# A change to a kernel

A Trainium2 kernel in Tile for eight cores. Each change is traced through the code before it is run; then its result is given, and at the end why.

## The inputs

From the reference program:

~~~python
kernel_name = 'mk_seq_postln_d1_jaxref_r4_c571bc'
~~~

The reference program's inputs, by name, type and shape, before any split over the cores:

~~~text
L0_attn_x: bfloat16 [2, 2048, 256]
L0_attn_w_qkv: bfloat16 [256, 16, 192]
L0_attn_b_qkv: bfloat16 [16, 192]
L0_attn_w_out: bfloat16 [16, 64, 256]
L0_attn_b_out: bfloat16 [256]
L0_ffn_w1_w: bfloat16 [1024, 256]
L0_ffn_w1_s: bfloat16 [1024]
L0_ffn_w2_w: bfloat16 [1024, 256]
L0_ffn_w2_s: bfloat16 [1024]
L0_ffn_h1_w: bfloat16 [1024, 1024]
L0_ffn_h1_s: bfloat16 [1024]
L0_ffn_h2_w: bfloat16 [1024, 1024]
L0_ffn_h2_s: bfloat16 [1024]
L0_ffn_w3_w: bfloat16 [256, 1024]
L0_ffn_w3_s: bfloat16 [256]
~~~

## The kernel

This version passes the check below.

~~~python
import collections
import contextlib
import math
import ml_dtypes
import numpy as np
import concourse.bass as bass
from concourse import mybir
from concourse.masks import make_identity
BF = mybir.dt.bfloat16
F32 = mybir.dt.float32
ACT = mybir.ActivationFunctionType
OP = mybir.AluOpType
PSUM = bass.MemoryType.PSUM
G8 = [list(range(8))]
S, DM, H, DH = 2048, 256, 16, 64
QT = 512
NC = S // QT
LIM = 30.0
QSCALE = 1.0 / math.sqrt(192.0)
EPS = 1e-5
def input_shard_spec():
    return {
        "L0_ffn_w1_w": (("core_a", "core_b", "hbm"), None),
        "L0_ffn_w2_w": (("core_a", "core_b", "hbm"), None),
        "L0_ffn_h1_w": (("core_a", "core_b", "hbm"), None),
        "L0_ffn_h2_w": (("core_a", "core_b", "hbm"), None),
        "L0_ffn_w3_w": (None, ("core_a", "core_b", "hbm")),
    }
GROUPS = ((0, 4), (4, 8), (12, 8), (20, 2))
def _bf(a):
    return np.asarray(a, dtype=np.float32).astype(ml_dtypes.bfloat16)
def _rope_tables():
    inv = 1.0 / 10000.0 ** (np.arange(0, DH, 2, dtype=np.float64) / DH)
    fr = np.outer(inv, np.arange(S, dtype=np.float64))
    cos = np.tile(np.cos(fr), (4, 1))
    sin = np.tile(np.sin(fr), (4, 1))
    t = np.stack([cos, sin], axis=1).reshape(128, 2, NC, QT).transpose(0, 2, 1, 3)
    return _bf(np.ascontiguousarray(t))
def _slopes():
    start = 2.0 ** (-(2.0 ** (-(math.log2(H) - 3))))
    return np.array([start * start**i for i in range(H)], dtype=np.float64) * 8.0
def _alibi_rows():
    slopes = _slopes()
    pos = np.arange(S)
    lo, hi = (pos % 128).astype(np.float64), (pos // 128 * 128).astype(np.float64)
    one = np.ones(S)
    t = np.zeros((8, 8, 4, 2, S), dtype=np.float64)
    for core in range(8):
        for h in range(4):
            sl = slopes[4 * h + core % 4]
            s1 = float(_bf([sl])[0])
            s2 = float(_bf([sl - s1])[0])
            for j, s in enumerate((s1, s2)):
                t[core, 4 * j + 0, h] = [s * one, hi]
                t[core, 4 * j + 1, h] = [s * one, lo]
                t[core, 4 * j + 2, h] = [-hi, s * one]
                t[core, 4 * j + 3, h] = [-lo, s * one]
    return _bf(t)
def _rotation():
    t = np.zeros((128, 128))
    for m in range(128):
        t[m ^ 32, m] = 1.0 if m & 32 else -1.0
    return _bf(t)
def _decay_tables():
    slopes = _slopes()
    p = np.arange(128)
    ev = np.ones((8, 128, 16, 2), dtype=np.float64)
    fq = np.zeros((8, 128, 4), dtype=np.float64)
    for core in range(8):
        s2, s3 = slopes[8 + core % 4], slopes[12 + core % 4]
        for kb in range(16):
            if kb < 12:
                ev[core, :, kb, 0] = np.exp(s2 * (128 * (kb - 12) + p))
            ev[core, :, kb, 1] = np.exp(s3 * (128 * (kb - 12) + p) - 10.0)
        for i in range(4):
            fq[core, :, i] = np.exp(-s2 * (128 * i + p))
    fq = np.where(fq < 1e-37, 0.0, fq)
    ev = np.where(ev < 1e-37, 0.0, ev)
    return _bf(ev.reshape(8, 128, 32)), fq.astype(np.float32)
REACH = (1, 2, 5, 16)
assert all(
    math.exp(2 * LIM - s * (128 * r + 1)) / (1 - math.exp(-s)) < 2.0**-24
    for r, s in zip(REACH[:3], _slopes()[3:12:4])
)
def kernel(tc, ins, outs):
    nc = tc.nc
    out = outs[0]
    x, wqkv, bqkv = ins["L0_attn_x"], ins["L0_attn_w_qkv"], ins["L0_attn_b_qkv"]
    rope_d = nc.inline_tensor(_rope_tables(), name="ropetab")
    alibi_d = nc.inline_tensor(_alibi_rows(), name="alibitab")
    rot_d = nc.inline_tensor(_rotation(), name="rottab")
    ev_t, fq_t = _decay_tables()
    ev_d = nc.inline_tensor(ev_t, name="evtab")
    fq_d = nc.inline_tensor(fq_t, name="fqtab")
    P = tc.tile_pool
    stack = contextlib.ExitStack()
    cst = stack.enter_context(P(name="const", bufs=1))
    wk = stack.enter_context(P(name="work", bufs=2))
    attstack = contextlib.ExitStack()
    att = attstack.enter_context(P(name="att", bufs=1))
    att2 = attstack.enter_context(P(name="att2", bufs=2))
    pp = attstack.enter_context(P(name="probs", bufs=4))
    vps = attstack.enter_context(P(name="vps", bufs=1))
    w = xb = rope = QK = V = wqk = None
    xsrc = x[:].rearrange("b (c t p) d -> b c p t d", c=NC, p=128)
    def load_w():
        nonlocal w
        w = att.tile([128, 2, 4, 192], BF, name="w")
        wsrc = wqkv[:].rearrange("(k p) (h g) f -> g k p h f", p=128, g=4)
        for k in range(2):
            nc.sync.dma_start(out=w[:, k], in_=wsrc[bass.ds(group, 1), k].squeeze(0))
    def load_x(chunks=range(NC)):
        nonlocal xb, rope, QK, V, wqk
        if 0 in chunks:
            xb = [att.tile([128, 4, DM], BF, name=f"xb{c}") for c in range(NC)]
            rope = att.tile([128, NC, 2, QT], BF, name="rope")
            QK = att.tile([128, 2, NC, 2, QT], BF, name="QK")
        for c in chunks:
            nc.sync.dma_start(out=xb[c][:], in_=xsrc[bass.ds(batch, 1), c].squeeze(0))
            (nc.scalar if c < 2 else nc.gpsimd).dma_start(out=rope[:, c], in_=rope_d[:, c])
        if NC - 1 not in chunks:
            return
        V = att.tile([128, 16, 4, 65], BF, name="V")
        nc.gpsimd.memset(V[:, :, :, 64:65], 1.0)
        wqk = att.tile([128, 2, 4, 4, 32], BF, name="wqk")
    def load_wqk():
        for k in range(2):
            nc.vector.tensor_copy(wqk[:, k], w[:, k, :, 0:128].rearrange("p h (s d) -> p s h d", d=32))
    pid = nc.partition_id()
    batch, group = pid // 4, pid % 4
    load_x(range(1))
    load_w()
    bsrc = bqkv[:].rearrange("(h g) f -> g h f", g=4)[bass.ds(group, 1)].squeeze(0)
    bqk = cst.tile([4, 4, 32], BF, name="bqk")
    nc.scalar.dma_start(out=bqk[:], in_=bsrc[:, 0:128].rearrange("h (s d) -> s h d", d=32))
    bqn = cst.tile([4, 2, 64], BF, name="bqn")
    for a in range(2):
        nc.scalar.dma_start(
            out=bqn[2 * a : 2 * a + 2],
            in_=bsrc[:, 64 * a : 64 * a + 64].rearrange("(p j) e -> p j e", j=2),
        )
    bvr = cst.tile([2, 2, 64], BF, name="bvr")
    nc.scalar.dma_start(out=bvr[:], in_=bsrc[:, 128:192].rearrange("(p j) d -> p j d", j=2))
    ident = cst.tile([128, 128], BF, name="ident")
    make_identity(nc, ident[:])
    nones = att.tile([128, 2, 128], BF, name="nones")
    nc.gpsimd.memset(nones[:], 0.0)
    for h in range(4):
        nc.gpsimd.memset(nones[32 * h : 32 * h + 32, 0, 32 * h : 32 * h + 32], 7.125)
        nc.gpsimd.memset(nones[32 * h : 32 * h + 32, 1, 32 * h : 32 * h + 32], 0.037109375)
    warm = att.tile([128, 256], BF, name="warm")
    nc.vector.memset(warm[:], 0.0)
    nones64 = att.tile([128, 2, 128], BF, name="nones64")
    nc.gpsimd.memset(nones64[:], 0.0)
    for j in range(2):
        nc.gpsimd.memset(nones64[64 * j : 64 * j + 64, 0, 64 * j : 64 * j + 64], 7.125)
        nc.gpsimd.memset(nones64[64 * j : 64 * j + 64, 1, 64 * j : 64 * j + 64], 0.037109375)
    mask = att.tile([128, 128], BF, name="mask")
    nc.gpsimd.memset(mask[:], 0.0)
    nc.gpsimd.affine_select(
        mask[:], mask[:], pattern=[[1, 128]], base=0, channel_multiplier=-1, compare_op=OP.is_ge, fill=-30000.0
    )
    ones = cst.tile([128, 1], BF, name="ones")
    nc.gpsimd.memset(ones[:], 1.0)
    nhalf = cst.tile([128, 1], F32, name="nhalf")
    nc.gpsimd.memset(nhalf[:], -0.5)
    load_x(range(1, NC))
    rotm = att.tile([128, 128], BF, name="rotm")
    nc.scalar.dma_start(out=rotm[:], in_=rot_d[:])
    wn = att.tile([128, 2, 2, 2, 128], BF, name="wn")
    for k in range(2):
        nc.vector.tensor_copy(
            wn[:, k].rearrange("p a r (j e) -> p a r j e", j=2),
            w[:, k, :, 0:128].rearrange("p (r j) (a e) -> p a r j e", j=2, a=2),
        )
    load_wqk()
    AUG = att.tile([128, 2, 2, QT], BF, name="AUG")
    asrc = alibi_d[bass.ds(pid, 1)].squeeze(0).rearrange("r (p j) s t -> j r p s t", j=2)
    for j in range(2):
        for p in range(2):
            nc.sync.dma_start(out=AUG[64 * j : 64 * j + 8, p], in_=asrc[j, :, p, :, 0:QT])
    ev = att.tile([128, 16, 2], BF, name="ev")
    nc.sync.dma_start(out=ev[:].rearrange("p a h -> p (a h)"), in_=ev_d[bass.ds(pid, 1)].squeeze(0))
    fq = att.tile([128, 4], F32, name="fq")
    nc.sync.dma_start(out=fq[:], in_=fq_d[bass.ds(pid, 1)].squeeze(0))
    wsh = att.tile([128, 2560], BF, name="wsh")
    nc.gpsimd.dma_start(out=wsh[:, 0:256], in_=ins["L0_ffn_w1_w"][:])
    nc.gpsimd.dma_start(out=wsh[:, 256:512], in_=ins["L0_ffn_w2_w"][:])
    nc.gpsimd.dma_start(out=wsh[:, 512:1536], in_=ins["L0_ffn_h1_w"][:])
    nc.gpsimd.dma_start(out=wsh[:, 1536:2560], in_=ins["L0_ffn_h2_w"][:])
    w3sh = att.tile([128, 2, 128], BF, name="w3sh")
    nc.gpsimd.dma_start(out=w3sh[:], in_=ins["L0_ffn_w3_w"][:].rearrange("(a p) i -> p a i", p=128))
    s3 = cst.tile([128, DM], BF, name="s3")
    nc.gpsimd.dma_start(out=s3[:], in_=ins["L0_ffn_w3_s"][:].partition_broadcast(128))
    srow = cst.tile([32, 128], BF, name="srow")
    for i, n in enumerate(("w1", "w2", "h1", "h2")):
        nc.gpsimd.dma_start(out=srow[8 * i : 8 * i + 8], in_=ins[f"L0_ffn_{n}_s"][:].rearrange("(j p) -> j p", p=128))
    wo = cst.tile([128, 4, 2, DM], BF, name="wo")
    wosrc = ins["L0_attn_w_out"][:].rearrange("(p j g) d m -> j p d g m", p=2, j=2)
    for j in range(2):
        for p in range(2):
            nc.gpsimd.dma_start(out=wo[64 * j : 64 * j + 64, :, p], in_=wosrc[j, p])
    bo = cst.tile([128, DM], BF, name="bo")
    nc.gpsimd.dma_start(out=bo[:], in_=ins["L0_attn_b_out"][:].partition_broadcast(128))
    xo = cst.tile([128, NC, DM], BF, name="xo")
    osrc = x[:].rearrange("b (c s t) d -> b s t c d", c=NC, s=8)
    for b in range(2):
        nc.sync.dma_start(out=xo[64 * b : 64 * b + 64], in_=osrc[b, bass.ds(pid, 1)].squeeze(0))
    bnd = cst.tile([128, NC + 1], F32, name="bnd")
    alpha = cst.tile([128, NC + 1], F32, name="alpha")
    recvb = [cst.tile([128, 8, 2, 66 if c == 3 else 64], BF, name=f"rb{c}") for c in range(NC)]
    wT = att.tile([128, 22, 128], BF, name="wT")
    wAll = [cst.tile([128, 8, n, 128], BF, name=f"wAll{i}") for i, (_, n) in enumerate(GROUPS)]
    x1 = cst.tile([128, NC, DM], BF, name="x1")
    x1T = cst.tile([128, 2, 512], BF, name="x1T")
    hA = cst.tile([128, 8, 512], BF, name="hA")
    z = cst.tile([128, 8, 256], BF, name="z")
    bq = cst.tile([128, 4], F32, name="bq")
    bvT = cst.tile([128, 2], F32, name="bvT")
    bqN = cst.tile([128, 4], F32, name="bqN")
    scl = cst.tile([128, 32], F32, name="scl")
    csl = cst.tile([128, 16], F32, name="csl")
    psum = contextlib.ExitStack()
    psm = psum.enter_context(P(name="psm", bufs=2, space=PSUM))
    pss = psum.enter_context(P(name="pss", bufs=2, space=PSUM))
    pso = psum.enter_context(P(name="pso", bufs=1, space=PSUM))
    def f_bq():
        pt = psm.tile([128, 4], BF, name="misc")
        nc.tensor.transpose(pt[:], bqk[:].rearrange("s h d -> s (h d)"), ident[0:4, 0:4])
        nc.vector.tensor_scalar(bq[:, 0:2], pt[:, 0:2], QSCALE, None, op0=OP.mult)
        nc.vector.tensor_copy(bq[:, 2:4], pt[:, 2:4])
        pn = psm.tile([128, 4], BF, name="misc")
        nc.tensor.transpose(pn[:], bqn[:].rearrange("s j e -> s (j e)"), ident[0:4, 0:4])
        nc.vector.tensor_scalar(bqN[:, 0:2], pn[:, 0:2], QSCALE, None, op0=OP.mult)
        nc.vector.tensor_copy(bqN[:, 2:4], pn[:, 2:4])
        pv = psm.tile([128, 2], BF, name="misc")
        nc.tensor.transpose(pv[:], bvr[:].rearrange("p j d -> p (j d)"), ident[0:2, 0:2])
        nc.vector.tensor_copy(bvT[:], pv[:])
    def f_scl():
        pt = psm.tile([128, 32], BF, name="misc")
        nc.tensor.transpose(pt[:], srow[:], ident[0:32, 0:32])
        nc.vector.tensor_copy(scl[:], pt[:])
        nc.vector.tensor_scalar(csl[:, 0:8], scl[:, 0:8], 0.5, None, op0=OP.mult)
        nc.vector.tensor_tensor(csl[:, 8:16], csl[:, 0:8], scl[:, 8:16], op=OP.mult)
        nc.gpsimd.tensor_tensor(xo[:], xo[:], bo[:].unsqueeze(1).to_broadcast([128, NC, DM]), op=OP.add)
    xT, E, SQ, R, VP = {}, {}, {}, {}, {}
    def f_xT(c, eng=None):
        xT[c] = att2.tile([128, 2, QT], BF, name="xT")
        pt = psm.tile([128, 2, QT], BF, name="misc")
        for t in range(4):
            for k in range(2):
                nc.tensor.transpose(pt[:, k, 128 * t : 128 * t + 128], xb[c][:, t, 128 * k : 128 * k + 128], ident[:])
        if eng is nc.scalar:
            nc.scalar.copy(xT[c][:], pt[:])
        else:
            nc.vector.tensor_copy(xT[c][:], pt[:])
    def qk_mm(c, s, pq):
        for k in range(2):
            nc.tensor.matmul(pq, wqk[:, k, s].rearrange("p h d -> p (h d)"), xT[c][:, k], start=k == 0, stop=k == 1)
    def qk_evac(c, s, pq):
        if c not in E:
            E[c] = att2.tile([128, 4, QT], BF, name="E")
        nc.scalar.activation(E[c][:, s], pq, ACT.Identity, bias=bq[:, s : s + 1], scale=QSCALE if s < 2 else 1.0)
    def f_qk(c, s):
        pq = psm.tile([128, QT], F32, name="misc")
        qk_mm(c, s, pq[:])
        qk_evac(c, s, pq[:])
    def f_qk2(c, a):
        pq = pss.tile([128, 2, 512], F32, name="Sp")
        for f in (qk_mm, qk_evac):
            for b in range(2):
                f(c, 2 * a + b, pq[:, b])
    def f_sq(c, a, eng):
        if c not in SQ:
            SQ[c] = att.tile([128, 4, QT], BF, name="sq")
        d, e = SQ[c][:, 2 * a : 2 * a + 2], E[c][:, 2 * a : 2 * a + 2]
        if eng is nc.scalar:
            nc.scalar.activation(d, e, ACT.Square)
        else:
            eng.tensor_tensor(d, e, e, op=OP.mult)
    def guard(i, pn):
        nc.vector.reduce_max(bnd[:, i : i + 1], pn, axis=mybir.AxisListType.X)
        m = wk.tile([128, 1], F32, name="lim")
        nc.vector.tensor_scalar(m[:], bnd[:, i : i + 1], LIM, 1.0 / LIM, op0=OP.max, op1=OP.mult)
        nc.vector.reciprocal(alpha[:, i : i + 1], m[:])
    def f_norm(c):
        pn = psm.tile([128, QT], F32, name="misc")
        for s_ in range(4):
            nc.tensor.matmul(pn[:], nones[:, s_ // 2], SQ[c][:, s_], start=s_ == 0, stop=s_ == 3)
        guard(c + 1, pn[:])
    first = {}
    def c0_proj(a):
        pq = pss.tile([128, 2, 512], F32, name="Sp")
        for p in range(2):
            for k in range(2):
                nc.tensor.matmul(pq[:, p], wn[:, k, a, p], xT[0][:, k], start=k == 0, stop=k == 1)
        e = first["E", a] = hA[:, 2 * a : 2 * a + 2]
        for p in range(2):
            nc.scalar.activation(
                e[:, p], pq[:, p], ACT.Identity, bias=bqN[:, 2 * a + p : 2 * a + p + 1], scale=QSCALE if a == 0 else 1.0
            )
    def c0_cos(a, eng):
        e = first["E", a]
        t = first["cos", a] = hA[:, 4 + 2 * a : 6 + 2 * a]
        nc.vector.tensor_tensor(t, e, rope[:, 0, 0:1].to_broadcast([128, 2, QT]), op=OP.mult)
        if 0 not in SQ:
            SQ[0] = att.tile([128, 4, QT], BF, name="sq")
        eng.tensor_tensor(SQ[0][:, 2 * a : 2 * a + 2], e, e, op=OP.mult)
    def c0_rot(a):
        pr = pss.tile([128, 2, 512], F32, name="Sp")
        for p in range(2):
            nc.tensor.matmul(pr[:, p], rotm[:], first["E", a][:, p], start=True, stop=True)
        r = first["rot", a] = z[:, 4 * a : 4 * a + 4].rearrange("p (r b) t -> p r (b t)", r=2)
        nc.scalar.copy(r, pr[:])
    def c0_sin(a):
        r, t = first["rot", a], first["cos", a]
        nc.vector.tensor_tensor(r, r, rope[:, 0, 1:2].to_broadcast([128, 2, QT]), op=OP.mult)
        nc.vector.tensor_tensor(r, r, t, op=OP.add)
    def c0_norm(p):
        pn = psm.tile([128, QT], F32, name="misc")
        for a in range(2):
            nc.tensor.matmul(pn[:], nones64[:, a], SQ[0][:, 2 * a + p], start=a == 0, stop=a == 1)
        guard(p, pn[:])
        for a in (1, 0):
            nc.vector.tensor_scalar(
                QK[:, p, 0, a], first["rot", a][:, p], alpha[:, p : p + 1], None, op0=OP.mult
            )
    def f_trig(c, a):
        if c not in R:
            R[c] = att2.tile([128, 2, 2, QT], BF, name="R")
        e = E[c][:, 2 * a : 2 * a + 2]
        tcos = att2.tile([128, 2, QT], BF, name="tcos")
        tsin = att2.tile([128, 2, QT], BF, name="tsin")
        nc.vector.tensor_tensor(tcos[:], e, rope[:, c, 0:1].to_broadcast([128, 2, QT]), op=OP.mult)
        nc.vector.tensor_tensor(tsin[:], e, rope[:, c, 1:2].to_broadcast([128, 2, QT]), op=OP.mult)
        nc.vector.tensor_tensor(R[c][:, 0, a], tcos[:, 0], tsin[:, 1], op=OP.subtract)
        nc.vector.tensor_tensor(R[c][:, 1, a], tcos[:, 1], tsin[:, 0], op=OP.add)
    def f_scale(c, a):
        nc.vector.tensor_scalar(R[c][:, :, a], R[c][:, :, a], alpha[:, c + 1 : c + 2], None, op0=OP.mult)
    def f_move(c, sl=slice(0, 2), other=None):
        for h in range(4):
            p, j = h // 2, h % 2
            for half in range(2):
                lo = 64 * j + 32 * half
                eng = other if other and half else nc.sync
                eng.dma_start(out=QK[lo : lo + 32, p, c, sl], in_=R[c][32 * h : 32 * h + 32, half, sl])
    def f_rope(c, guarded=True):
        f_trig(c, 1)
        f_trig(c, 0)
        if guarded:
            f_norm(c)
        for a in (1, 0):
            if guarded:
                f_scale(c, a)
            f_move(c, slice(a, a + 1))
    def f_v(c, t2, eng=None):
        pv = psm.tile([128, 2, 4, 64], F32, name="misc")
        for i in range(2):
            t = 2 * t2 + i
            for k in range(2):
                nc.tensor.matmul(
                    pv[:, i], xT[c][:, k, 128 * t : 128 * t + 128], w[:, k, :, 128:192], start=k == 0, stop=k == 1
                )
        dst = V[:, 4 * c + 2 * t2 : 4 * c + 2 * t2 + 2, :, 0:64]
        if eng is nc.scalar:
            nc.scalar.copy(dst, pv[:])
        else:
            nc.vector.tensor_copy(dst, pv[:])
    def f_decay(c, g):
        if c not in VP:
            VP[c] = vps.tile([128, 4 * c + 4, 2, 65], BF, name=f"VP{c}")
        lo = 12 - 4 * c + 4 * g
        hs = slice(0 if g < c and c - g < 3 else 1, 2)
        n = hs.stop - hs.start
        nc.gpsimd.tensor_tensor(
            VP[c][:, 4 * g : 4 * g + 4, hs], V[:, 4 * g : 4 * g + 4, 2 + hs.start : 4],
            ev[:, lo : lo + 4, hs].unsqueeze(3).to_broadcast([128, 4, n, 65]), op=OP.mult,
        )
    def f_wtrans(g):
        m = min(4, 22 - 4 * g)
        pt = psm.tile([128, 4, 128], BF, name="misc")
        for i in range(m):
            j = 4 * g + i
            src = wsh[:, 128 * j : 128 * j + 128] if j < 20 else w3sh[:, j - 20]
            nc.tensor.transpose(pt[:, i], src, ident[:])
        if g < 5:
            nc.vector.tensor_copy(wT[:, 4 * g : 4 * g + m], pt[:, 0:m])
        else:
            nc.vector.tensor_tensor(
                wT[:, 20:22], pt[:, 0:2], s3[:].rearrange("p (a f) -> p a f", a=2), op=OP.mult
            )
    On, SB = {}, {}
    def f_otrans(c, hp):
        pt = psm.tile([128, QT], BF, name="misc")
        for i in range(4):
            nc.tensor.transpose(
                pt[:, 128 * i : 128 * i + 128],
                On[c][:, i, 2 * hp : 2 * hp + 2, :].rearrange("p h d -> p (h d)"),
                ident[:],
            )
        if c not in SB:
            SB[c] = att2.tile([128, 8, 2, 66 if c == 3 else 64], BF, name="sendb3" if c == 3 else "sendb")
        if c == 3 and hp == 0:
            nc.gpsimd.memset(SB[c][:, :, 0, 64:66], 0.0)
        if c == 3 and hp == 1:
            top = wk.tile([128, 1], F32, name="top")
            nc.vector.reduce_max(top[:], bnd[:], axis=mybir.AxisListType.X)
            nc.vector.tensor_scalar(
                SB[c][:, :, 1, 64:66], top[:].unsqueeze(2).to_broadcast([128, 8, 2]), LIM, None, op0=OP.is_gt
            )
        nc.vector.tensor_scalar(
            SB[c][:, :, hp, 0:64], pt[:].rearrange("p (s t) -> p s t", s=8), bvT[:, hp : hp + 1], None, op0=OP.add
        )
    def finish_head(c, h, O):
        if c not in On:
            On[c] = att2.tile([128, 4, 4, DH], BF, name="On")
        Ov = O[:, 0:260].rearrange("p (q e) -> p q e", e=65)
        rec = wk.tile([128, 4], F32, name="rec")
        nc.vector.reciprocal(rec[:], Ov[:, :, 64])
        nc.vector.tensor_tensor(
            On[c][:, :, h, :], Ov[:, :, 0:64], rec[:].unsqueeze(2).to_broadcast([128, 4, 64]), op=OP.mult
        )
    def layernorm(dst, src):
        st = wk.tile([128, 6], F32, name="st")
        nc.vector.bn_stats(st[:], src)
        mv = wk.tile([128, 2], F32, name="mv")
        nc.vector.bn_aggr(mv[:], st[:])
        ve = wk.tile([128, 1], F32, name="ve")
        nc.vector.tensor_scalar(ve[:], mv[:, 1:2], EPS, None, op0=OP.add)
        rs = wk.tile([128, 1], F32, name="rs")
        nc.gpsimd.tensor_tensor(rs[:], ve[:], nhalf[:], op=OP.pow)
        nc.vector.tensor_scalar(dst, src, mv[:, 0:1], rs[:], op0=OP.subtract, op1=OP.mult)
    def f_post1(c, pool):
        pr = pool.tile([128, DM], F32, name="misc")
        for g in range(4):
            for j in range(2):
                for b in range(2):
                    nc.tensor.matmul(
                        pr[64 * b : 64 * b + 64], recvb[c][:, 4 * b + g, j, 0:64], wo[:, g, j],
                        start=(g, j) == (0, 0), stop=(g, j) == (3, 1),
                    )
        r = wk.tile([128, DM], F32, name="r")
        nc.vector.tensor_tensor(r[:], pr[:], xo[:, c], op=OP.add)
        layernorm(x1[:, c], r[:])
    def f_post2(c, pool):
        pt = pool.tile([128, 2, 128], BF, name="misc")
        for k in range(2):
            nc.tensor.transpose(pt[:, k], x1[:, c, 128 * k : 128 * k + 128], ident[:])
        nc.vector.tensor_copy(x1T[:, :, 128 * c : 128 * c + 128], pt[:])
    def f_w12(o, lo, n, pool):
        p2 = pool.tile([128, 2, 256], F32, name="misc")
        pu, pv = p2[:, 0], p2[:, 1]
        for i, pt in enumerate((pu, pv)):
            for k in range(2):
                nc.tensor.matmul(
                    pt[:, 0:n], wAll[0][:, o, 2 * i + k], x1T[:, k, lo : lo + n],
                    start=(i, k) == (0, 0), stop=k == 1, skip_group_check=True,
                )
        th = wk.tile([128, 256], BF, name="th")
        nc.scalar.activation(th[:, 0:n], pu[:, 0:n], ACT.Tanh, scale=csl[:, o : o + 1])
        nc.vector.scalar_tensor_tensor(th[:, 0:n], th[:, 0:n], 1.0, pv[:, 0:n], op0=OP.add, op1=OP.mult)
        nc.vector.scalar_tensor_tensor(
            hA[:, o, lo : lo + n], pu[:, 0:n], csl[:, 8 + o : 9 + o], th[:, 0:n], op0=OP.mult, op1=OP.mult
        )
    def a2a(c):
        n = cc.remote_dma_broadcast_einops(
            recvb[c][:], SB[c][:], remote_sem=cc.sems[c], rearrange="R p S j t -> S p R j t"
        )
        cc.wait_inc(cc.sems[c], n, acquire=[recvb[c][:]])
    def f_h1pre(o):
        pu = psm.tile([128, 256], F32, name="misc")
        for k in range(8):
            nc.tensor.matmul(pu[:], wAll[1][:, o, k], hA[:, k, 0:256], start=k == 0, stop=k == 7)
        nc.scalar.activation(z[:, o], pu[:], ACT.Copy, scale=scl[:, 16 + o : 17 + o])
    cc = None
    with tc.collective(replica_groups=G8, shared_outs=[t[:] for t in recvb + wAll], sems=8) as cc:
        def wgather(i):
            lo, n = GROUPS[i]
            k = cc.remote_dma_broadcast_einops(
                wAll[i][:], wT[:, lo : lo + n], remote_sem=cc.sems[4 + i], repeat="R p a f -> S p R a f"
            )
            cc.wait_inc(cc.sems[4 + i], k, acquire=[wAll[i][:]])
        def pieces(c, h, kbs):
            r = []
            for kb in kbs:
                i = max(0, kb - 4 * c)
                r.append((h, kb, i, min(4, kb + REACH[h] + 1 - 4 * c) - i))
            return r
        def bins(c):
            b = 4 * c
            if c == 0:
                half = (
                    [(2, [0]), (2, [1, 3]), (2, [2], 0, [0]), (0, [1, 2]), (0, [3])],
                    [(3, [0]), (3, [1, 3]), (3, [2], 1, [2]), (1, [0, 3]), (1, [1])],
                )
            else:
                far = [(3, [k]) for k in range(b)]
                off = [(2, [b - 5, b - 3])] if c > 1 else [(2, [b - 3])]
                half = (
                    off + [(2, [b - 2]), (2, [b - 1]), (2, [b - 4, b + 2]), (2, [b]), (2, [b + 1, b + 3])]
                    + [(0, [b - 1, b, b + 3]), (0, [b + 1, b + 2])],
                    far + [(3, [b]), (3, [b + 1, b + 3]), (3, [b + 2])]
                    + [(1, [b - 2, b]), (1, [b - 1, b + 2]), (1, [b + 1, b + 3])],
                )
            return [
                [sum((pieces(c, e[k], e[k + 1]) for k in range(0, len(e), 2)), []) for e in hf] for hf in half
            ]
        units, first_unit, left, ends = [], [], {}, {}
        for c in range(NC):
            first_unit.append(len(units))
            b0, b1 = bins(c)
            extra = max(0, len(b1) - len(b0))
            us = [(b1[k], b1[k + 1]) for k in range(0, extra - extra % 2, 2)]
            rest = b1[extra - extra % 2 :]
            us += [(b0[k] if k < len(b0) else [], rest[k]) for k in range(len(rest))]
            for u in us:
                for bank in u:
                    for h, kb, i, n in bank:
                        left[c, h] = left.get((c, h), 0) + 1
                        ends[c, h] = len(units)
                        if kb < 4 * c:
                            left[c, h, "off"] = left.get((c, h, "off"), 0) + 1
                units.append((c, u))
        first_unit.append(len(units))
        Ptile, Obank, late = {}, {}, []
        def scores(u):
            c, banks = units[u]
            Sp = pss.tile([128, 2, 512], F32, name="Sp")
            todo, width = [], []
            for b, bank in enumerate(banks):
                col = 0
                for k, (h, kb, i, n) in enumerate(bank):
                    todo.append((k, b, col, h, kb, i, n))
                    col += 128 * n
                width.append(col)
            todo.sort()
            for k, b, col, h, kb, i, n in todo:
                rows, p = slice(64 * (h % 2), 64 * (h % 2) + 64), h // 2
                aug = h < 2 or (h == 2 and kb >= 4 * c)
                diag = kb >= 4 * c
                nc.tensor.matmul(
                    Sp[:, b, col : col + 128 * n],
                    QK[rows, p, kb // 4, 1, 128 * (kb % 4) : 128 * (kb % 4) + 128],
                    QK[rows, p, c, 0, 128 * i : 128 * (i + n)],
                    start=col == 0, stop=not (aug or diag), skip_group_check=True,
                )
            for k, b, col, h, kb, i, n in todo:
                rows, p = slice(64 * (h % 2), 64 * (h % 2) + 8), h // 2
                if h < 2 or (h == 2 and kb >= 4 * c):
                    d = 128 * (4 * c + i - kb)
                    nc.tensor.matmul(
                        Sp[:, b, col : col + 128 * n], AUG[rows, p, 1, 0:128], AUG[rows, p, 0, d : d + 128 * n],
                        start=False, stop=kb < 4 * c, skip_group_check=True,
                    )
            for k, b, col, h, kb, i, n in todo:
                if kb >= 4 * c:
                    nc.tensor.matmul(
                        Sp[:, b, col : col + 128], ident[:], mask[:], start=False, stop=True, skip_group_check=True
                    )
            Ptile[u] = pp.tile([128, 2, 512], BF, name="Pt")
            for b in range(2):
                lo, hi = (0, 2) if width[0] == width[1] else (b, b + 1)
                if b < lo or hi == 2 and lo == 0 and b or not width[b]:
                    continue
                nc.scalar.activation(Ptile[u][:, lo:hi, 0 : width[b]], Sp[:, lo:hi, 0 : width[b]], ACT.Exp)
        def piece_values(c, u, b, col, h, kb, i, n):
            first = (c, h) not in Obank
            if first:
                Obank[c, h] = pso.tile([128, 512], F32, name=f"O{h % 2}")
            O = Obank[c, h]
            scaled = h == 3 or (h == 2 and kb < 4 * c)
            vv = VP[c][:, kb, h - 2] if scaled else V[:, kb, h]
            for t in range(n):
                nc.tensor.matmul(
                    O[:, 65 * (i + t) : 65 * (i + t) + 65], Ptile[u][:, b, col + 128 * t : col + 128 * t + 128], vv,
                    start=first and t == 0, stop=left[c, h] == 1, skip_group_check=True,
                )
            left[c, h] -= 1
            if kb < 4 * c:
                left[c, h, "off"] -= 1
                if h == 2 and not left[c, h, "off"]:
                    with tc.high_priority():
                        Ov = O[:, 0:260].rearrange("p (q e) -> p q e", e=65)
                        nc.vector.tensor_tensor(
                            Ov, Ov, fq[:].unsqueeze(2).to_broadcast([128, 4, 65]), op=OP.mult
                        )
            if not left[c, h]:
                with tc.high_priority():
                    finish_head(c, h, O)
        def values(u):
            c, banks = units[u]
            todo, after = [], []
            for b, bank in enumerate(banks):
                col = 0
                for h, kb, i, n in bank:
                    e = (c, u, b, col, h, kb, i, n)
                    mixed = h == 2 and kb >= 4 * c and left.get((c, h, "off"))
                    (after if mixed else todo).append(e)
                    col += 128 * n
            todo = late + todo
            late[:] = after
            todo.sort(key=lambda e: (ends[e[0], e[4]] > u, (e[0], e[4]) not in Obank))
            for e in todo:
                piece_values(*e)
        fill = collections.defaultdict(list)
        def at(u, f, *a):
            fill[u].append((f, a))
        for i, s_ in enumerate((2, 3, 0, 1)):
            at(i, f_qk, 2, s_)
            at(8 + i, f_qk, 3, s_)
        at(3, f_sq, 2, 1, nc.gpsimd), at(3, f_sq, 2, 0, nc.gpsimd)
        at(4, f_v, 2, 0), at(4, f_v, 2, 1), at(6, f_xT, 3), at(7, f_rope, 2)
        at(11, f_sq, 3, 1, nc.gpsimd), at(11, f_sq, 3, 0, nc.gpsimd)
        at(12, f_v, 3, 0), at(13, f_v, 3, 1), at(16, f_rope, 3)
        at(0, f_decay, 1, 0), at(1, f_decay, 1, 1)
        for g in range(3):
            at(7 + g, f_decay, 2, g)
        for g in range(4):
            at(14 + g, f_decay, 3, g)
        at(6, f_scl)
        for g in range(6):
            at(1 + g, f_wtrans, g)
        at(2, wgather, 0), at(4, wgather, 1), at(6, wgather, 2), at(7, wgather, 3)
        for c in range(NC):
            done = sorted((max(ends[c, 2 * hp], ends[c, 2 * hp + 1]) + 4, hp) for hp in range(2))
            for u, hp in done:
                at(u, f_otrans, c, hp)
            at(u, a2a, c)
            if c < 3:
                at(u + 6, f_post1, c, psm), at(u + 9, f_post2, c, psm)
        for o in range(8):
            at(27 + o, f_w12, o, 0, 256, psm)
            at(min(36 + o, 42), f_h1pre, o)
            at(39 + o // 2, f_w12, o, 256, 128, psm)
        with tc.manual_schedule(engines={mybir.EngineType.PE}):
            for i in range(18):
                pw = psm.tile([128, 256], F32, name="misc")
                nc.tensor.matmul(pw[:], warm[:, 0:128], warm[:], start=True, stop=True)
            f_bq()
            with tc.high_priority():
                f_xT(0)
                c0_proj(1)
                c0_cos(1, nc.vector)
                c0_proj(0)
                c0_cos(0, nc.vector)
                c0_rot(1)
                f_xT(1, nc.scalar)
                c0_rot(0)
                c0_sin(1)
                c0_sin(0)
                c0_norm(0)
                c0_norm(1)
            f_v(0, 0, nc.scalar)
            f_qk2(1, 1)
            f_qk2(1, 0)
            f_v(0, 1, nc.scalar)
            f_decay(0, 0)
            f_sq(1, 1, nc.scalar)
            f_sq(1, 0, nc.scalar)
            f_xT(2, nc.scalar)
            f_v(1, 0, nc.scalar)
            f_rope(1)
            f_v(1, 1, nc.scalar)
            n = len(units)
            for u in range(n + 5):
                if u < n:
                    scores(u)
                if 0 <= u - 2 < n:
                    values(u - 2)
                for f, a in fill.pop(u, ()):
                    f(*a)
            assert not fill, sorted(fill)
    attstack.close()
    psum.close()
    flag = []
    def f_flag(pool):
        bad = cst.tile([128, 1], BF, name="bad")
        nc.vector.tensor_reduce(bad[:], recvb[3][:, :, 1, 64], axis=mybir.AxisListType.X, op=OP.max)
        yield
        pf = pool.tile([1, 1], F32, name="misc")
        nc.tensor.matmul(pf[:], bad[:], ones[:], start=True, stop=True)
        fl = cst.tile([1, 1], mybir.dt.int32, name="flag")
        nc.vector.tensor_copy(fl[:], pf[:])
        yield
        flag.append(nc.values_load(fl[:], min_val=0, max_val=128))
        yield
    def f_h(li, o, lo, n):
        src, dst = ((hA, hB), (hB, hC))[li]
        pu = psf.tile([128, 512], F32, name="misc")
        for k in range(8):
            nc.tensor.matmul(pu[:, 0:n], wAll[1 + li][:, o, k], src[:, k, lo : lo + n], start=k == 0, stop=k == 7)
        sc = 16 + 8 * li + o
        nc.scalar.activation(dst[:, o, lo : lo + n], pu[:, 0:n], ACT.Gelu, scale=scl[:, sc : sc + 1])
    def f_w3(cs, pipelined=False):
        n = len(cs)
        mv = wk.tile([128, n, 2], F32, name=f"mv{n}")
        rr = []
        for i, c in enumerate(cs):
            py = psf.tile([128, DM], F32, name="misc")
            for k in range(8):
                nc.tensor.matmul(
                    py[:], hC[:, k, 128 * c : 128 * c + 128], wAll[3][:, k].rearrange("p a f -> p (a f)"),
                    start=k == 0, stop=k == 7,
                )
            r = ffn.tile([128, DM], F32, name=f"r{c}")
            nc.vector.tensor_tensor(r[:], py[:], x1[:, c], op=OP.add)
            st = wk.tile([128, 6], F32, name="st")
            nc.vector.bn_stats(st[:], r[:])
            nc.vector.bn_aggr(mv[:, i], st[:])
            rr.append(r)
        ve = wk.tile([128, n], F32, name=f"ve{n}")
        nc.vector.tensor_scalar(ve[:], mv[:, :, 1], EPS, None, op0=OP.add)
        rs = wk.tile([128, n], F32, name=f"rs{n}")
        nc.gpsimd.tensor_tensor(rs[:], ve[:], nhalf[:].to_broadcast([128, n]), op=OP.pow)
        for i, c in enumerate(cs):
            y = ffn.tile([128, DM], BF, name=f"y{c}")
            nc.vector.tensor_scalar(
                y[:], rr[i][:], mv[:, i, 0:1], rs[:, i : i + 1], op0=OP.subtract, op1=OP.mult
            )
            k = cc.remote_dma_broadcast_einops(yall[c][:], y[:], remote_sem=cc.sems[c], repeat="R p f -> S p R f")
            cc.wait_inc(cc.sems[c], k, acquire=[yall[c][:]])
            for b in range(2):
                nc.sync.dma_start(out=ov[b, c], in_=yall[c][64 * b : 64 * b + 64])
    ov = out[:].rearrange("b (c r t) d -> b c t r d", c=NC, r=8)
    @contextlib.contextmanager
    def ffn_stage():
        nonlocal psf, ffn, hB, hC, yall, cc
        with (
            P(name="psf", bufs=8, space=PSUM, reuse_waits="tile") as psf,
            P(name="ffn", bufs=1, reuse_waits="tile") as ffn,
        ):
            hB = ffn.tile([128, 8, 512], BF, name="hB")
            hC = ffn.tile([128, 8, 512], BF, name="hC")
            yall = [ffn.tile([128, 8, DM], BF, name=f"yall{c}") for c in range(NC)]
            with tc.collective(replica_groups=G8, shared_outs=[t[:] for t in yall], sems=4) as cc:
                yield
    psf = ffn = hB = hC = yall = None
    ET = mybir.EngineType
    with ffn_stage(), tc.manual_schedule(engines={ET.PE, ET.DVE, ET.Pool}):
        nc.scalar.activation(hB[:, :, 0:256], z[:], ACT.Gelu)
        for o in range(8):
            f_h(0, o, 256, 128)
            if o == 6:
                f_post1(3, psf)
        flagging = f_flag(psf)
        next(flagging)
        for o in range(8):
            f_h(1, o, 0, 256)
            if o == 1:
                f_post2(3, psf)
            if o > 2:
                f_w12(o - 3, 384, 128, psf)
        f_w12(5, 384, 128, psf)
        next(flagging)
        f_w12(6, 384, 128, psf)
        f_w12(7, 384, 128, psf)
        f_w3((0, 1))
        for o in range(8):
            f_h(1, o, 256, 128)
        for o in range(2):
            f_h(0, o, 384, 128)
        f_w3((2,))
        for o in range(2, 8):
            f_h(0, o, 384, 128)
        for o in range(8):
            f_h(1, o, 384, 128)
        f_w3((3,))
        next(flagging)
    def safe():
        nonlocal att, att2, psm, cc
        with contextlib.ExitStack() as st:
            att = st.enter_context(P(name="satt", bufs=1))
            att2 = st.enter_context(P(name="satt2", bufs=1))
            psm = st.enter_context(P(name="spsm", bufs=2, space=PSUM))
            pss1 = st.enter_context(P(name="spss", bufs=1, space=PSUM))
            pso1 = st.enter_context(P(name="spso", bufs=1, space=PSUM))
            load_w()
            load_x()
            load_wqk()
            for d in (E, SQ, R, SB):
                d.clear()
            AL = att.tile([8, 4, 2, S], BF, name="AL")
            nc.sync.dma_start(
                out=AL[:].rearrange("r h s t -> r (h s t)"),
                in_=alibi_d[bass.ds(pid, 1)].squeeze(0).rearrange("r h s t -> r (h s t)"),
            )
            maskT = att.tile([128, 128], BF, name="maskT")
            nc.gpsimd.memset(maskT[:], 0.0)
            nc.gpsimd.affine_select(
                maskT[:], maskT[:], pattern=[[-1, 128]], base=0, channel_multiplier=1, compare_op=OP.is_ge, fill=-1e30
            )
            with tc.collective(replica_groups=G8, shared_outs=[t[:] for t in recvb], sems=4) as cc:
                for c in range(NC):
                    f_xT(c)
                    for s_ in range(4):
                        f_qk(c, s_)
                    f_rope(c, False)
                    f_v(c, 0)
                    f_v(c, 1)
                    On[c] = att2.tile([128, 4, 4, DH], BF, name="On")
                    for h in range(4):
                        for i in range(4):
                            qb = 4 * c + i
                            Sp = pss1.tile([128, S], F32, name="S")
                            pr = slice(64 * (h % 2), 64 * (h % 2) + 64)
                            q0 = 128 * qb
                            for ck in range(c + 1):
                                n = QT if ck < c else 128 * (i + 1)
                                k0 = QT * ck
                                nc.tensor.matmul(
                                    Sp[:, k0 : k0 + n],
                                    QK[pr, h // 2, c, 0, 128 * i : 128 * i + 128],
                                    QK[pr, h // 2, ck, 1, 0:n],
                                    start=True, stop=False, skip_group_check=True,
                                )
                                nc.tensor.matmul(
                                    Sp[:, k0 : k0 + n], AL[0:8, h, 0, q0 : q0 + 128], AL[0:8, h, 1, k0 : k0 + n],
                                    start=False, stop=ck < c, skip_group_check=True,
                                )
                            nc.tensor.matmul(
                                Sp[:, 128 * qb : 128 * qb + 128], ident[:], maskT[:], start=False, stop=True,
                                skip_group_check=True,
                            )
                            L = 128 * (qb + 1)
                            nm = wk.tile([128, 1], F32, name="nm")
                            nc.vector.reduce_max(nm[:], Sp[:, 0:L], axis=mybir.AxisListType.X)
                            nc.vector.tensor_scalar(nm[:], nm[:], -1.0, None, op0=OP.mult)
                            Pq = att2.tile([128, S], BF, name="Pq")
                            nc.scalar.activation(Pq[:, 0:L], Sp[:, 0:L], ACT.Exp, bias=nm[:])
                            O = pso1.tile([128, 65], F32, name="O")
                            for k0 in range(0, qb + 1, 8):
                                m = min(8, qb + 1 - k0)
                                pt = pso1.tile([128, 8, 128], BF, name="PT")
                                for j in range(m):
                                    nc.tensor.transpose(pt[:, j], Pq[:, 128 * (k0 + j) : 128 * (k0 + j) + 128], ident[:])
                                PT = att2.tile([128, 8, 128], BF, name="PTs")
                                nc.vector.tensor_copy(PT[:, 0:m], pt[:, 0:m])
                                for j in range(m):
                                    kb = k0 + j
                                    nc.tensor.matmul(O[:], PT[:, j], V[:, kb, h, :], start=kb == 0, stop=kb == qb)
                            rec = wk.tile([128, 1], F32, name="rec1")
                            nc.vector.reciprocal(rec[:], O[:, 64:65])
                            nc.vector.tensor_scalar(On[c][:, i, h, :], O[:, 0:64], rec[:], None, op0=OP.mult)
                    for hp in range(2):
                        f_otrans(c, hp)
                    a2a(c)
                    f_post1(c, psm)
                    f_post2(c, psm)
                for o in range(8):
                    f_w12(o, 0, 256, psm)
                    f_w12(o, 256, 256, psm)
        with ffn_stage():
            for li in range(2):
                for o in range(8):
                    f_h(li, o, 0, 512)
            f_w3((0, 1, 2))
            f_w3((3,))
    with tc.If(flag[0] > 0):
        safe()
    stack.close()
~~~

## The check

Each version is built for the chip and then run in the instruction-level simulator with its race detector on. The run must end, and the outputs must be finite and agree with the reference within bounds. A version can fail by a data race, a semaphore race, a deadlock, NaN or inf, wrong values, a read of memory that it has not written, or a refusal by the build. The simulator fills memory that was never written with NaN and refuses most reads of bytes that still belong to an earlier tile. Tile gives a tile its slot at its first write; tiles of one tag take their slots in the order in which the code first writes them, while other ready work may be reordered; a deadlock over slots is found when the kernel is built. The race detector takes semaphore waits and drains, with what follows from them, as order. Queue order serves between TensorE's matmuls and transposes, except in the row-tile case below; on another engine it does not order a compute instruction's write after an earlier compute instruction's read, whatever the distance. It also counts as data races, when nothing orders them, two engines on one PSUM bank and 32-partition quadrant, reads included; two matmuls from different row tiles of one tiling mode into one bank and quadrant; and two Pool instructions in which different Q7 cores both read or both write the same 16 partitions, the cores being counted from each operand's start partition. A wait on an engine's compute instruction covers its earlier compute instructions. Most reads of SBUF or PSUM bytes last written under another tensor's name are refused, padding included.

## Change 1, to the kernel above

~~~diff
--- before.py
+++ after.py
@@ -349,10 +349,10 @@
         f_trig(c, 0)
         if guarded:
             f_norm(c)
-        for a in (1, 0):
-            if guarded:
-                f_scale(c, a)
-            f_move(c, slice(a, a + 1))
+        if guarded:
+            f_scale(c, 1)
+            f_scale(c, 0)
+        f_move(c)
     def f_v(c, t2, eng=None):
         pv = psm.tile([128, 2, 4, 64], F32, name="misc")
         for i in range(2):
@@ -448,13 +448,13 @@
             nc.tensor.transpose(pt[:, k], x1[:, c, 128 * k : 128 * k + 128], ident[:])
         nc.vector.tensor_copy(x1T[:, :, 128 * c : 128 * c + 128], pt[:])
     def f_w12(o, lo, n, pool):
-        p2 = pool.tile([128, 2, 256], F32, name="misc")
+        p2 = pool.tile([128, 2, 512], F32, name="Sp") if pool is pss else pool.tile([128, 2, 256], F32, name="misc")
         pu, pv = p2[:, 0], p2[:, 1]
         for i, pt in enumerate((pu, pv)):
             for k in range(2):
                 nc.tensor.matmul(
                     pt[:, 0:n], wAll[0][:, o, 2 * i + k], x1T[:, k, lo : lo + n],
-                    start=(i, k) == (0, 0), stop=k == 1, skip_group_check=True,
+                    start=k == 0 and (i == 0 or pool is pss), stop=k == 1, skip_group_check=True,
                 )
         th = wk.tile([128, 256], BF, name="th")
         nc.scalar.activation(th[:, 0:n], pu[:, 0:n], ACT.Tanh, scale=csl[:, o : o + 1])
@@ -607,11 +607,11 @@
             fill[u].append((f, a))
         for i, s_ in enumerate((2, 3, 0, 1)):
             at(i, f_qk, 2, s_)
-            at(8 + i, f_qk, 3, s_)
+            at(7 + i, f_qk, 3, s_)
         at(3, f_sq, 2, 1, nc.gpsimd), at(3, f_sq, 2, 0, nc.gpsimd)
-        at(4, f_v, 2, 0), at(4, f_v, 2, 1), at(6, f_xT, 3), at(7, f_rope, 2)
-        at(11, f_sq, 3, 1, nc.gpsimd), at(11, f_sq, 3, 0, nc.gpsimd)
-        at(12, f_v, 3, 0), at(13, f_v, 3, 1), at(16, f_rope, 3)
+        at(4, f_rope, 2), at(5, f_v, 2, 0), at(5, f_v, 2, 1), at(5, f_xT, 3)
+        at(10, f_sq, 3, 1, nc.gpsimd), at(10, f_sq, 3, 0, nc.gpsimd)
+        at(12, f_v, 3, 0), at(13, f_v, 3, 1), at(14, f_rope, 3)
         at(0, f_decay, 1, 0), at(1, f_decay, 1, 1)
         for g in range(3):
             at(7 + g, f_decay, 2, g)
@@ -627,11 +627,11 @@
                 at(u, f_otrans, c, hp)
             at(u, a2a, c)
             if c < 3:
-                at(u + 6, f_post1, c, psm), at(u + 9, f_post2, c, psm)
+                at(u + 5, f_post1, c, psm), at(u + 8, f_post2, c, psm)
         for o in range(8):
             at(27 + o, f_w12, o, 0, 256, psm)
-            at(min(36 + o, 42), f_h1pre, o)
-            at(39 + o // 2, f_w12, o, 256, 128, psm)
+            at(38 + o // 2, f_w12, o, 256, 128, pss if o > 3 else psm)
+            at(min(38 + o, 42), f_h1pre, o)
         with tc.manual_schedule(engines={mybir.EngineType.PE}):
             for i in range(18):
                 pw = psm.tile([128, 256], F32, name="misc")
~~~

### Trace

1. The hunks in order.
 - `f_rope`: the two-trip loop of scale and move becomes `f_scale(c, 1)`, `f_scale(c, 0)`, then one `f_move(c)` with its default `sl=slice(0, 2)`. It touches R[c], alpha, QK and the sync DMA queue.
 - `f_w12` tile: with `pool is pss` it takes a [128, 2, 512] F32 tile of tag Sp, otherwise the old misc tile.
 - `f_w12` start flag: `k == 0 and (i == 0 or pool is pss)`.
 - `f_qk(3, ·)` moves from units 8..11 to 7..10.
 - `f_rope(2)` 7→4, `f_v(2, ·)` 4→5, `f_xT(3)` 6→5, `f_sq(3, ·)` 11→10, `f_rope(3)` 16→14.
 - `f_post1` moves from u+6 to u+5, and `f_post2` from u+9 to u+8.
 - `f_w12(o, 256, 128)` moves from 39+o//2 to 38+o//2, with pss for o>3. `f_h1pre` moves from min(36+o, 42) to min(38+o, 42).

2. Is the merged move the same data? R[c] is [128, 2, 2, 512], indexed half, a, t. The source `R[c][32 * h : 32 * h + 32, half, sl]` is [32, 2, 512]; the destination `QK[lo : lo + 32, p, c, sl]` is [32, 2, 512] out of [128, 2, 4, 2, 512]. For h=3, half=1: p=1, lo=64+32=96, rows 96..127. The eight (h, half) pairs give eight distinct (lo, p) targets, each covering a=0 and a=1, so every byte formerly moved by sixteen DMAs is moved by eight. Partitions come from dim 0 on both sides. Both scales precede the DMA in the code and write the R bytes it reads, so Tile makes the DMA wait for both. In `safe`, `f_rope(c, False)` skips norm and scale and still moves both halves.

3. The unit count fixes every schedule question. For c=0 both halves have 5 bins, giving 5 units. For c=1, b=4: b0 has 1+5+2=8 and b1 has 4+3+3=10; extra 2 makes 1 unit plus 8, giving 9. For c=2: 8 and 14, so 3+8=11. For c=3: 8 and 18, so 5+8=13. The total is 38, with chunk starts 0, 5, 14, 25. The loop runs u=0..42, and `assert not fill` needs every key at most 42. The latest keys are `min(38 + o, 42)` = 42 and, for c=3, at most 37+4=41. The assertion holds.

4. `f_rope(2)` at unit 4: are E[2] and SQ[2] written? `at(i, f_qk, 2, s_)` fills units 0..3 with s=2, 3, 0, 1. Unit 3 runs f_qk(2,1) and then both `f_sq` calls, because they are appended after the f_qk loop. Unit 4 comes after, so all four E columns and SQ columns exist in code order. PE may stall in `f_norm(2)` until Pool finishes the squares. Those depend on ScalarE evacuations of matmuls already earlier on PE, so there is no cycle. QK chunk 2 is first needed by scores(14); the move is traced at 4.

5. Slot order for xT, two slots: xT[2] follows xT[0], and xT[3] at unit 5 follows xT[1]. Readers of xT[1] are f_qk2 and f_v(1, ·), all before the unit loop. Readers of xT[2] are f_qk(2, ·) at 0..3 and f_v(2, ·) at unit 5, and its slot is not the one xT[3] takes. f_qk(3,2) at unit 7 follows f_xT(3) at 5. This closes.

6. E, SQ and R. E[3] first writes at unit 7 into E[1]'s slot; E[1]'s readers, f_sq(1) and f_trig(1), precede the loop. The single `sq` slot: SQ[3] first writes at unit 10, while SQ[2]'s last reader `f_norm(2)` is at unit 4. At unit 10, f_qk(3,1) was appended before the two f_sq(3), so E[3][:, 0:2] is complete. R[3] at unit 14 follows R[1], whose last reader is f_move(1). tcos and tsin are consumed within each f_trig. None of these slots is released by an instruction traced after its next claimant, so no slot cycle forms.

7. Does V arrive late anywhere? f_v(2, ·) moved to unit 5. f_decay(2, 2), reading `V[:, 8:12]`, is at unit 9, and the values of chunk 2 start after unit 14. f_v(3, ·) stays at 12 and 13, and f_decay(3, 3) at 17. QK chunk 3 is moved at 14 and read from scores(25). All are after their writers.

8. Post stages. Chunk ends are at most 4, 13, 24, so the sends fall no later than units 8, 17, 28. post1 falls at 13, 22, 33 and post2 at 16, 25, 36. `a2a(c)` carries the wait with `acquire=[recvb[c][:]]`, traced before post1, so the shorter distance can cost only stall time. xo gets its bias in f_scl at 6, before 13. The first `f_w12(o, 0, 256)` at 27 reads x1T columns 0..255, finished by post2(1) at 25. `f_w12(o, 256, 128)` now begins at 38 and reads columns 256..383, written at 36. wAll[0] is gathered at unit 2.

9. `f_h1pre` at 38..42 reads hA columns 0..255 for all k, written by f_w12 at 27..34. The interleaved f_w12 calls write columns 256..383. z is overwritten long after c0_norm read its rotation, and `hB` reads z after the loop.

10. The new PSUM use: o=4, 5 at unit 40 and o=6, 7 at unit 41, in tag Sp. The last score tile is scores(37) at u=37, so the claimants follow tiles 36 and 37, whose only readers are Exp activations. The shape matches the tag exactly: two 2 KiB banks. pss 4 + psm 2 + pso 2 banks = 8, unchanged. Here pu is bank 0 and pv is bank 1 of the tile.

11. Start flags, first trip i=0, k=0: start clears bank 0, and k=1 accumulates. With i=1, k=0, pss makes start True, clearing bank 1. Without this, stale set bits from the score matmuls would add: the Trainium skill's PSUM page states a first_mm matmul clears the whole 2 KiB bank containing its output, and only that bank. For misc, pu and pv share one bank (2·256·4 = 2 KiB), start is only at (0, 0), and pv's bits were cleared by it. Both flag patterns are right.

12. Could Tanh on bank 0 meet PE writing bank 1? Those are different banks, which the same page says run clean. Tanh waits for pu's matmuls. The first VectorE op reads th and pv, the second pu and th: one PSUM tensor input each, and each op waits for th in turn. VectorE reads pu only after Tanh has finished. Only columns 0:n, n=128, are read, and all were written under this tile.

13. Is `pool is pss` safe outside the main loop? pss is assigned in `kernel` and never rebound; `safe` rebinds psm and uses `pss1`. So psf and the new psm take the misc branch, and no closed pool is used.

14. Weighing: shifted fills keep each writer ahead of its reader, and no key exceeds 42. The riskiest new access is pv in the second bank of the borrowed Sp tile; it is closed by `start=k == 0 and (i == 0 or pool is pss)`. The next is f_norm(2) at unit 4, closed by f_sq at unit 3. No fault was found, so the forecast is a pass. What remains is uncertainty over the scheduler's placement around the earlier PE stalls.

Verdict before the run: it passes the check (chance of passing: 88 in 100).

### Result

The version passed the check.

## Why change 1 passed

A near version read memory that it had not written, or went out of bounds:

~~~text
concourse.bass_interp.WorkerFailure: Worker process crashed during simulation: 1 (exit code 1), 2 (exit code 1), 3 (exit code 1), 4 (exit code 1), 5 (exit code 1), 6 (exit code 1), 7 (exit code 1), 8 (exit code 1)
Worker 1 raised RuntimeError: Attempt to read data for psum tensor Sp_1660 (id: 142) accessed memory that's potentially conflicting with
- Sp_1502 (line 528, id: 129)
(The other workers' errors are in this exception's `raised`, and on stderr.)
~~~

From that version to this one:

~~~diff
--- before.py
+++ after.py
@@ -455,5 +455,5 @@
                 nc.tensor.matmul(
                     pt[:, 0:n], wAll[0][:, o, 2 * i + k], x1T[:, k, lo : lo + n],
-                    start=(i, k) == (0, 0), stop=k == 1, skip_group_check=True,
+                    start=k == 0 and (i == 0 or pool is pss), stop=k == 1, skip_group_check=True,
                 )
         th = wk.tile([128, 256], BF, name="th")
~~~

The place most likely to break is the value half of `f_w12` when it borrows a score tile. There `p2` is [128, 2, 512] F32, so `pu` and `pv` lie in two 2 KiB banks. A start on `pu` cannot clear the bits of `pv`'s bank: the Trainium skill's PSUM page gives a zero region of one bank times the quadrants written, and has a matmul without `first_mm` add where the bit is set.

The line that keeps it right is `start=k == 0 and (i == 0 or pool is pss)`, which starts each bank once. In the misc tile both halves share one bank, so the single start on `pu` also clears `pv`'s columns.

The near version kept `start=(i, k) == (0, 0)`. The first `pv` matmul then accumulated onto bits that score matmuls had set in the slot's previous use. Its message refuses a read for Sp_1660 that conflicts with Sp_1502. The message does not name the instruction, but the start flag is the only line that differs, so the refused read is that accumulating one. Sp_1502 is an earlier score tile: line 528, counted back from the hunk at line 607, is the `Sp = pss.tile(...)` of `scores`. On a chip, by the PSUM page, old scores would be added (not run).

The other hunks keep writers ahead of readers: `f_sq` of chunk 2 at unit 3, `f_rope` at 4, and no fill beyond 42.

The trace in hindsight. The forecast was right. Step 11 decided it: it found that start on `pu` clears only its own bank and that score bits would otherwise be added into `pv`, which the near version's refusal bears out. Recounted: 5, 9, 11 and 13 units make 38; the borrowed tiles fall at units 40 and 41; the last fill is 42; eight PSUM banks are used. Step 14's doubt about scheduler placement around the earlier PE stalls rested on no printed line; the pass settles it for this build.

To carry over. When a matmul group pair moves from a tile inside one PSUM bank to a tile spanning two, check that the first matmul into each bank carries the start flag, since a start clears only the bank it writes.
